# A change to a kernel

A Trainium2 kernel in raw Bass. Each change is traced through the code before it is run; then its result is given, and at the end why.

## The inputs

From the reference program:

~~~python
kernel_name = 'mk_gnn_resnorm_d2_gnn_r8_24be26'
~~~

The reference program's inputs, by name, type and shape:

~~~text
x: float32 [12500, 64]
src: int32 [212500]
dst: int32 [212500]
edge_attr_16: float32 [212500, 16]
L0_gnn_W1: float32 [144, 64]
L0_gnn_b1: float32 [64]
L0_gnn_W2: float32 [144, 64]
L0_gnn_b2: float32 [64]
L0_gnn_W3: float32 [144, 64]
L0_gnn_b3: float32 [64]
L1_gnn_W_edge: float32 [2, 64, 16]
L1_gnn_b_edge: float32 [2, 64]
L1_gnn_W_pre: float32 [2, 64, 192]
L1_gnn_b_pre: float32 [2, 64]
L1_gnn_W_post: float32 [2, 64, 1024]
L1_gnn_b_post: float32 [2, 64]
L1_gnn_W_lin: float32 [2, 64, 64]
L1_gnn_b_lin: float32 [2, 64]
L1_gnn_bn_gamma: float32 [2, 64]
L1_gnn_bn_beta: float32 [2, 64]
~~~

## The kernel

This version passes the check below. Parts that the changes do not touch are left out, as marked.

~~~python
from contextlib import ExitStack
import numpy as np
import concourse.bass as bass
from concourse import mybir
F32 = mybir.dt.float32
I32 = mybir.dt.int32
I16 = mybir.dt.int16
BF16 = mybir.dt.bfloat16
ALU = mybir.AluOpType
ACT = mybir.ActivationFunctionType
AX_X = mybir.AxisListType.X
N, E, D, FE = 12500, 212500, 64, 16
P = 128
G = 8
H = 2
J = G // H
GE = G * P
SLOTS = 4
NG = -(-E // (GE * SLOTS)) * SLOTS
EP = NG * GE
CH = 512
NCH = -(-N // CH)
NP = NCH * CH
assert N + P <= NP
B = CH // P
BLOCKS = -(-N // P)
TURNS = NG // SLOTS
KC = D + FE + 1
RESET = -float(2.0 ** 127)
EPS_LN = 1e-5
EPS_STD = 1e-5
EPS_BN = 1e-5
AVG_LOG = float(np.log(17.0))
LAYERS = 2
def gate(eng):
    eng.nop(nofuse=True)
# ... lines 37 to 44 left out
        sb = lambda name, shape, dt=F32: ctx.enter_context(nc.sbuf_tensor(name + tag, shape, dt))
        ps = lambda name, shape, dt=F32: ctx.enter_context(nc.psum_tensor(name + tag, shape, dt))
        sems = []
        def sem(name):
            sems.append(nc.alloc_semaphore(name + tag))
            return sems[-1]
# ... lines 51 to 59 left out
        sb, ps, sem = chip.scope(ctx)
# ... lines 61 to 64 left out
        rows = sb("rows", [1, 2, NG], I32)
# ... lines 66 to 70 left out
        s_rows = sem("s_rows")
        s_flags = sem("s_flags")
        s_v = sem("s_v")
        s_zero = sem("s_zero")
# ... lines 75 to 78 left out
        block = ctx.enter_context(nc.Block())
# ... lines 80 to 96 left out
        def _(pool):
            pool.iota(chip.ramp[:, :], [[1, P]], base=0, channel_multiplier=0,
                      allow_small_or_imprecise_dtypes=True)
            pool.iota(chip.shifts[:, :], [[-P, NP // P]], base=0, channel_multiplier=0,
                      allow_small_or_imprecise_dtypes=True)
            pool.memset(chip.ident[:, :], 0.0).then_inc(s_zero, 1)
            pool.wait_ge(s_zero, 1)
            pool.affine_select(out=chip.ident[:, :], in_=chip.ident[:, :], compare_op=ALU.not_equal,
                               fill=1.0, base=0, pattern=[[-1, P]], channel_multiplier=1).then_inc(s_pool, 1)
# ... lines 106 to 153 left out
        def _(pe):
            pe.wait_ge(s_row, 1)
            pe.matmul(p_first[:, 0:NG], ones[:, :], wf[:, 4, 1:], start=True, stop=True).then_inc(s_first, 1)
def edge_views(src_pad, g):
    return src_pad[bass.ds(g * GE, GE)].rearrange("(h p j) -> p h j", h=H, p=P)
def build_hot(chip, v, hot, table, entry, beyond=None):
# ... lines 160 to 167 left out
def load_entry(chip, eng, row, entry, low, high):
    return eng.value_load(chip.regs[0:1, row, bass.ds(entry, 1)], min_val=low, max_val=high)
# ... lines 170 to 172 left out
        before = load_entry(chip, eng, 1, entry, 0, NG * NP // P)
        with eng.Fori(1, windows) as n:
            body(n, eng.snap((before + n).with_bounds(min_val=1, max_val=NG * NP // P)))
def finished_blocks(chip, eng, lag, k, body, ready=None):
    bound = lambda at: eng.value_load(chip.blocks[0:1, lag, bass.ds(at, 1)], min_val=0, max_val=BLOCKS)
    low, high = bound(k + 1), bound(k + 2)
    with eng.If(high > low):
        if ready:
            ready()
        with eng.Fori(low, high) as c:
            body(c.with_bounds(min_val=0, max_val=BLOCKS - 1) if hasattr(c, "with_bounds") else c)
def conv_pass(chip, table, src_pad, ea_pad, W, bias, out_rows, relu, first=False):
    nc = chip.nc
    acc = chip.acc
    M = KC if first else D
    with ExitStack() as ctx:
        sb, ps, sem = chip.scope(ctx)
# ... lines 190 to 205 left out
        s_w = sem("s_w")
# ... lines 207 to 211 left out
        s_cnt = sem("s_cnt")
# ... lines 213 to 215 left out
        s_out = sem("s_out")
        scratch = sb("scratch", [1, 3])
# ... lines 218 to 223 left out
        s_added = sem("s_added")
        s_hot_x = sem("s_hot_x")
        s_part_x = sem("s_part_x")
        s_added_x = sem("s_added_x")
        block = ctx.enter_context(nc.Block())
# ... lines 229 to 252 left out
        def _(pool):
            with pool.Fori(0, NG // SLOTS) as k:
                for r in range(SLOTS):
                    pool.wait_ge(s_idx[r], k * 16 + 16)
                    gate(pool)
                    for j in range(G):
                        pool.indirect_dma_start(
                            out=data[:, r, j, 0:D], out_offset=None, in_=table[:, :],
                            in_offset=bass.IndirectOffsetOnAxis(ap=idx[:, r, j:j + 1], axis=0),
                        ).then_inc(s_row[r], 16)
# ... lines 263 to 279 left out
                def summed():
                    e = (k + 1) * SLOTS
                    total = (load_entry(chip, act, 0, e, 1, NP // P)
                             + load_entry(chip, act, 1, e, 0, NG * NP // P))
                    act.wait_ge(s_added, e + SLOTS)
                    act.wait_ge(s_added_x, act.snap(total.with_bounds(min_val=1, max_val=NG * NP // P)))
# ... lines 286 to 322 left out
        def _(v):
            def add(base, n, sums):
                at = v.snap((base + n * P).with_bounds(min_val=0, max_val=NP - P))
# ... lines 326 to 341 left out
            v.memset(acc[0:M, :], 0.0).then_inc(s_added, SLOTS)
            v.memset(scratch[:, 0:1], 0.0).then_inc(s_added_x, 1)
            v.memset(scratch[:, 2:3], 0.0).then_inc(s_h, 1)
            last_k = NG // SLOTS - 1
            build_hot(chip, v, hot[:, 0], chip.dst, 1).then_inc(s_hot, 1)
            def body(k, r, ahead):
# ... lines 348 to 351 left out
            def rows(c):
                v.wait_ge(s_sums, c + 1)
                v.tensor_copy(part_s[:, :], p_sums[:, 0:D + 1]).then_inc(s_cnt, 1)
                v.wait_ge(s_cnt, c + 1)
# ... lines 356 to 362 stand in the diff
                if relu:
                    ins.then_inc(s_pre, 1)
                    v.wait_ge(s_pre, c + 1)
                    ins = v.tensor_scalar(h_row(c), conv[:, :], 0.0, None, ALU.max)
                ins.then_inc(s_h, 1)
            with v.Fori(0, last_k) as k:
                for r in range(SLOTS):
                    body(k, r, True)
# ... lines 371 to 374 left out
def pipeline(eng, *stages):
# ... lines 376 to 378 left out
    def turn(t):
        for lag, body in stages:
            if 0 <= t - lag < NCH:
                body(t - lag, (t - lag) % 2, (t - lag) // 2)
    for t in range(start):
        turn(t)
    with eng.Fori(0, pairs) as k:
        for t in (start, start + 1):
            for lag, body in stages:
                c = t - lag
                body(k * 2 + c, c % 2, k + c // 2)
    for t in range(start + 2 * pairs, NCH + deep):
        turn(t)
def reused(eng, sem, c):
    if not isinstance(c, int):
        eng.wait_ge(sem, c - 1)
    elif c >= 2:
        eng.wait_ge(sem, c - 1)
# ... lines 397 to 450 stand in the diff
    W = NP // P // PIECES
    with ExitStack() as ctx:
        sb, ps, sem = chip.scope(ctx)
        b = sb("b", [P, PIECES * W, D])
        sq = sb("sq", [P, W, D])
        mean = sb("mean", [P, PIECES, W])
        var = sb("var", [P, PIECES, W])
        eps = sb("eps", [P, 1])
# ... lines 459 to 463 left out
        s_out = sem("s_out")
        block = ctx.enter_context(nc.Block())
        view = lambda t, n: t[n * W * P:(n + 1) * W * P, :].rearrange("(c p) f -> p c f", p=P)
        piece = lambda t, n: t[:, n * W:(n + 1) * W, :]
        @block.sync
        def _(sp):
            for n in range(PIECES):
                sp.dma_start(piece(b, n), view(b_rows, n)).then_inc(s_a[n], 16)
                if load is not None:
                    sp.dma_start(piece(a, n), view(load, n)).then_inc(s_a[n], 16)
            for n in range(PIECES):
                sp.wait_ge(s_norm, n + 1)
                sp.dma_start(view(out_rows, n), piece(b, n)).then_inc(s_out, 16)
            sp.wait_ge(s_out, 16 * PIECES)
        @block.scalar
        def _(act):
            for n in range(PIECES):
                act.wait_ge(s_var, n + 1)
                nc.scalar.activation(var[:, n, :], var[:, n, :], ACT.Sqrt, bias=eps[:, 0:1],
                                     scale=1.0 / D).then_inc(s_sd, 1)
        @block.vector
        def _(v):
            steps = [0]
# ... lines 487 to 491 left out
            def finish(n):
# ... lines 493 to 495 left out
                v.tensor_tensor(piece(b, n), piece(a, n), r3, ALU.mult).then_inc(s_norm, 1)
            for n in range(PIECES):
                v.wait_ge(s_a[n], 16 if load is None else 32)
# ... lines 499 to 501 left out
                then(v.tensor_scalar(mean[:, n, :], mean[:, n, :], 1.0 / D, None, ALU.mult))
                m3 = mean[:, n, :].unsqueeze(2).broadcast_to([P, W, D])
                then(v.tensor_tensor(x, x, m3, ALU.subtract))
                then(v.tensor_tensor(sq[:, :, :], x, x, ALU.mult))
                v.tensor_reduce(var[:, n, :], sq[:, :, :], AX_X, ALU.add).then_inc(s_var, 1)
                if n:
                    finish(n - 1)
            finish(PIECES - 1)
# ... lines 510 to 596 stand in the diff
        sb, ps, sem = chip.scope(ctx)
        xin = sb("xin", [P, 2, B, D])
        xt = sb("xt", [D, 2, CH])
        stage = sb("stage", [P, 2, B, D])
        p_x = ps("p_x", [D, 2, CH])
        p_q = ps("p_q", [P, 2, CH])
        s_in = [sem(f"s_in{i}") for i in (0, 1)]
# ... lines 604 to 607 left out
        s_out = [sem(f"s_out{i}") for i in (0, 1)]
        block = ctx.enter_context(nc.Block())
        @block.sync
        def _(sp):
            def load(c, i, n):
                reused(sp, s_turn, c)
                gate(sp)
                sp.dma_start(xin[:, i], rows_of(x_rows, c)).then_inc(s_in[i], 16)
# ... lines 616 to 623 left out
        def _(pe):
            def turn(c, i, n):
                pe.wait_ge(s_in[i], n * 16 + 16)
                reused(pe, s_xt, c)
                gate(pe)
                for b in range(B):
                    t = pe.transpose(p_x[:, i, b * P:(b + 1) * P], xin[:, i, b, :], chip.ident[:, :])
                t.then_inc(s_turn, 1)
# ... lines 632 to 641 left out
        def _(act):
            def evict(c, i, n):
                act.wait_ge(s_turn, c + 1)
                reused(act, s_q, c)
                nc.scalar.copy(xt[:, i, :], p_x[:, i, :]).then_inc(s_xt, 1)
            pipeline(act, (1, evict))
        @block.vector
        def _(v):
            def to_rows(c, i, n):
                v.wait_ge(s_q, c + 1)
                stored(v, s_out[i], c, n)
# ... lines 653 to 659 stand in the diff
        sb, ps, sem = chip.scope(ctx)
        idx = sb("idx", [P, SLOTS, G], I32)
        data = sb("data", [P, SLOTS, G, D])
        feat = sb("feat", [FE, 2, GE])
# ... lines 664 to 666 left out
        reset = sb("reset", [P, 2, GE], BF16)
        run = sb("run", [P, 2, GE])
# ... lines 669 to 674 stand in the diff
        p_back = ps("p_back", [P, GE])
        part = ps("part", [P, 2, 2, P])
# ... lines 677 to 681 left out
        s_t = sem("s_t")
# ... lines 683 to 690 left out
        s_part = sem("s_part")
        s_added = sem("s_added")
# ... lines 693 to 706 stand in the diff
                for r in range(SLOTS):
                    g = k * SLOTS + r
                    sp.wait_ge(s_t, g + 1)
                    sp.dma_start(idx[:, r, :].rearrange("p (h j) -> p h j", h=H),
                                 edge_views(src_pad, g)).then_inc(s_idx[r], 16)
                    sp.wait_ge(s_flag, g + 1)
                    sp.dma_start(feat[:, r % 2, :], ea_t[:, bass.ds(g * GE, GE)]).then_inc(s_edge[r % 2], 16)
# ... lines 714 to 716 left out
        def _(pool):
            with pool.Fori(0, NG // SLOTS) as k:
                for r in range(SLOTS):
                    pool.wait_ge(s_idx[r], k * 16 + 16)
                    gate(pool)
                    for j in range(G):
                        pool.indirect_dma_start(
                            out=data[:, r, j, :], out_offset=None, in_=q_rows[:, :],
                            in_offset=bass.IndirectOffsetOnAxis(ap=idx[:, r, j:j + 1], axis=0),
                        ).then_inc(s_row[r], 16)
        @block.tensor
        def _(pe):
            def front(k, r):
# ... lines 730 to 733 left out
                for j in range(G):
                    at = (j // J) * CH + j % J
# ... lines 736 to 744 left out
            def turn_back(e, par):
# ... lines 746 to 748 left out
                for j in range(G):
                    at = (j // J) * CH + j % J
# ... lines 751 to 762 left out
            def sum_stage(e, slot, turn=None):
# ... lines 764 to 774 left out
                def more(n, x):
# ... lines 776 to 779 left out
                    pe.wait_ge(s_added_x, x + 1)
                    gate(pe)
                further_windows(chip, pe, e, more)
            def body(k, r, has_next):
# ... lines 784 to 786 left out
                def turn():
                    pe.wait_ge(s_split, i + 1)
                    gate(pe)
                    for j in range(G):
                        at = (j // J) * CH + j % J
                        m = pe.transpose(p_turn[:, at:at + CH - J + 1:J],
# ... lines 793 to 802 stand in the diff
                act.wait_ge(s_flag, g + 3)
                act.wait_ge(s_run, g)
                nc.scalar.copy(reset[:, r % 2, :], p_flag[:, :]).then_inc(s_reset, 1)
            def split(g, r):
                act.wait_ge(s_t, g + 1 + SLOTS)
                t = t3[:, r, :, 1, :]
                nc.scalar.mul(t3[:, r, :, 0, :], t, -1.0)
                nc.scalar.activation(t3[:, r, :, 2, :], t, ACT.Square).then_inc(s_split, 1)
            def copy_back(e):
                act.wait_ge(s_back, e + 1)
                nc.scalar.copy(back[:, :, :].rearrange("p j f -> p (j f)"), p_back[:, :]).then_inc(s_bcopy, 1)
            def body(k, r, has_next):
                i = k * SLOTS + r
                if has_next:
                    copy_flags(i + 1, r + 1)
# ... lines 818 to 828 stand in the diff
                g = k * SLOTS + r
                v.wait_ge(s_row[r], k * 16 * G + 16 * G)
                v.wait_ge(s_feat, g + 1)
                v.tensor_tensor(t3[:, r, :, 1, :], data[:, r, :, :],
                                p_feat[:, :].rearrange("p (j f) -> p j f", j=G), ALU.add).then_inc(s_t, 1)
            def add(base, n, x):
                at = v.snap((base + n * P).with_bounds(min_val=0, max_val=NP - P))
                return v.tensor_tensor(acc[:, :, bass.ds(at, P)], acc[:, :, bass.ds(at, P)], part[:, x], ALU.add)
            def finish(e, par):
                base = load_entry(chip, v, 2, e, 0, N)
                v.wait_ge(s_part, e + 1)
                v.wait_ge(s_added, e + 1)
                add(base, 0, 0).then_inc(s_added, 1)
                def more(n, x):
                    v.wait_ge(s_added, e + 2)
                    build_hot(chip, v, hot[:, par, 0], chip.dst, e, n)
                    build_hot(chip, v, hot[:, par, 1], chip.last, e, n).then_inc(s_hot_x, 1)
                    v.wait_ge(s_part_x, x)
                    add(base, n, 1).then_inc(s_added_x, 1)
                    v.wait_ge(s_added_x, x + 1)
                further_windows(chip, v, e, more)
            def body(k, r, has_next):
# ... lines 851 to 854 left out
                build_hot(chip, v, hot[:, r % 2, 1], chip.last, i + 1).then_inc(s_hot, 1)
                v.wait_ge(s_turn, i + 1)
                v.wait_ge(s_reset, i + 2)
                v.wait_ge(s_run, i + 1)
# ... lines 859 to 864 stand in the diff
            v.memset(hot[:, 1], 0.0).then_inc(s_hot, 1)
            v.memset(ones[:, :], 1.0).then_inc(s_ready, 1)
# ... lines 867 to 1028 stand in the diff
    with ExitStack() as ctx:
        sb, ps, sem = chip.scope(ctx)
        c = sb("c", [D, 6])
# ... lines 1032 to 1035 left out
        block = ctx.enter_context(nc.Block())
        @block.vector
        def _(v):
            v.memset(c[:, 5:6], EPS_BN)
            v.tensor_reduce(c[:, 0:1], x, AX_X, ALU.add).then_inc(s_v, 1)
            v.wait_ge(s_v, 1)
            v.tensor_scalar(c[:, 1:2], c[:, 0:1], -1.0 / N, None, ALU.mult).then_inc(s_mean, 1)
# ... lines 1043 to 1050 left out
        def _(act):
            act.wait_ge(s_mean, 1)
            nc.scalar.activation(chip.acc2[0:D, 1, 0:N], x, ACT.Square, bias=c[:, 1:2],
                                 accum_out=c[:, 2:3]).then_inc(s_sq, 1)
            act.wait_ge(s_sq, 1)
            nc.scalar.activation(c[:, 3:4], c[:, 2:3], ACT.Sqrt, bias=c[:, 5:6], scale=1.0 / N).then_inc(s_sd, 1)
def batch_norm_rows(chip, scale, shift, out_rows, next_w=None, q_rows=None):
    nc = chip.nc
    with ExitStack() as ctx:
        sb, ps, sem = chip.scope(ctx)
        xt = sb("xt", [D, 2, CH])
        stage = sb("stage", [P, 2, B, D])
        q_stage = sb("q_stage", [P, 2, B, D])
        p_x = ps("p_x", [P, 2, CH])
# ... lines 1065 to 1070 left out
        s_out = [sem(f"s_out{i}") for i in (0, 1)]
        s_q_out = [sem(f"s_q_out{i}") for i in (0, 1)]
        block = ctx.enter_context(nc.Block())
# ... lines 1074 to 1104 left out
        def _(v):
            def to_rows(c, i, n):
                v.wait_ge(s_turn, c + 1)
                stored(v, s_out[i], c, n)
                v.tensor_copy(stage[:, i, :, :],
                              p_x[:, i, 0:B * D].rearrange("p (b f) -> p b f", b=B)).then_inc(s_stage, 1)
            pipeline(v, (1, to_rows))
        @block.sync
        def _(sp):
            def store(c, i, n):
                sp.wait_ge(s_stage, c + 1)
                gate(sp)
                sp.dma_start(rows_of(out_rows, c), stage[:, i]).then_inc(s_out[i], 16)
                if next_w:
                    sp.wait_ge(s_q_stage, c + 1)
                    gate(sp)
                    sp.dma_start(rows_of(q_rows, c), q_stage[:, i]).then_inc(s_q_out[i], 16)
            pipeline(sp, (2, store))
            for i in (0, 1):
                sp.wait_ge(s_out[i], final_count(i))
                if next_w:
                    sp.wait_ge(s_q_out[i], final_count(i))
def gnn(nc, x_pad, src_pad, dst_pad, ea_pad, ea_t, W1, b1, W2, b2, W3, b3, We, be, Wp, bp, Wo, bo, Wl, bl,
# ... lines 1128 to 1134 stand in the diff
    x2 = nc.dram_tensor("x2_rows", [NP, D], F32, kind="Internal").ap()
    x3 = nc.dram_tensor("x3_rows", [NP, D], F32, kind="Internal").ap()
    q_rows = nc.dram_tensor("q_rows", [NP, D], F32, kind="Internal").ap()
    with ExitStack() as ctx:
        sb, ps, sem = chip.scope(ctx)
        chip.ramp = sb("ramp", [P, P])
        chip.shifts = sb("shifts", [P, NP // P])
        chip.ident = sb("ident", [P, P])
        chip.dst = sb("dst", [P, NG + 1, G])
# ... lines 1144 to 1149 stand in the diff
            pna_weights(chip, w, layer, We, be, Wp, bp, Wo, bo, Wl, bl, bn_g, bn_b)
        with ExitStack() as l0:
# ... lines 1152 to 1160 stand in the diff
        source_table(chip, ws[0], x1, q_rows)
        with ExitStack() as l1:
            sb, ps, sem = chip.scope(l1)
            chip.acc2 = sb("acc2", [P, 2, NP])
# ... lines 1165 to 1172 stand in the diff
            sb, ps, sem = chip.scope(end)
            rows_3 = sb("rows_3", [P, NP // P, D])
            residual_norm(chip, rows_3, x1, out, load=x3)
# ... lines 1176 to 1206 left out
~~~

## The check

Each version is built for the chip and then run in the instruction-level simulator with its race detector on. The run must end, and the outputs must be finite and agree with the reference within bounds. A version can fail by a data race, a semaphore race, a deadlock, NaN or inf, wrong values, a read of memory that it has not written, or a refusal by the build. The simulator fills memory that was never written with NaN and refuses most reads of bytes that still belong to an earlier tile.

## Change 1, to the kernel above

~~~diff
--- before.py
+++ after.py
@@ -356,7 +356,7 @@
                 v.wait_ge(s_conv, c + 1)
                 cnt = part_s[:, D:D + 1]
                 if first:
-                    v.tensor_copy(chip.cnt[:, bass.ds(c, 1)], cnt)
+                    v.tensor_copy(chip.deg[:, 0, bass.ds(c, 1)], cnt)
                 out = conv[:, :] if relu else h_row(c)
                 ins = v.scalar_tensor_tensor(out=out, in0=p_own[:, 0:D], scalar=cnt, in1=part_s[:, 0:D],
                                              op0=ALU.mult, op1=ALU.add)
@@ -397,54 +397,39 @@
 def stored(eng, sem, c, n):
     if not isinstance(c, int) or c >= 2:
         eng.wait_ge(sem, n * 16)
-def spread(row, c, parts):
-    return row[bass.ds(c * CH, CH)].rearrange("(a n) -> a n", a=1).broadcast_to([parts, CH])
 def final_count(i):
     return 16 * ((NCH + 1 - i) // 2)
 def rows_of(t, c):
     return t[bass.ds(c * CH, CH), :].rearrange("(b p) f -> p b f", p=P)
-def degree_rows(chip, rows):
+def degree_scales(chip):
     nc = chip.nc
-    R = NP // P
+    cnt, rden, has, lacks, amp, att = (chip.deg[:, n, :] for n in range(6))
     with ExitStack() as ctx:
         sb, ps, sem = chip.scope(ctx)
-        d = sb("d", [P, 7, R])
+        deg = sb("deg", [P, BLOCKS])
+        log = sb("log", [P, BLOCKS])
+        inv = sb("inv", [P, BLOCKS])
         one = sb("one", [P, 1])
-        s_cnt = sem("s_cnt")
-        s_in = sem("s_in")
         s_deg = sem("s_deg")
         s_log = sem("s_log")
-        s_rows = sem("s_rows")
-        s_out = sem("s_out")
         block = ctx.enter_context(nc.Block())
-        view = lambda n: rows[n].rearrange("(p r) -> p r", p=P)
-        @block.sync
-        def _(sp):
-            sp.dma_start(rows[0].rearrange("(a n) -> a n", a=1), chip.acc[KC - 1:KC, :]).then_inc(s_cnt, 16)
-            sp.wait_ge(s_cnt, 16)
-            sp.dma_start(d[:, 0, :], view(0)).then_inc(s_in, 16)
-            sp.wait_ge(s_rows, 4)
-            for n in range(1, 5):
-                sp.dma_start(view(n), d[:, n, :]).then_inc(s_out, 16)
-            sp.wait_ge(s_out, 64)
         @block.scalar
         def _(act):
             act.wait_ge(s_deg, 2)
-            nc.scalar.activation(d[:, 6, :], d[:, 5, :], ACT.Ln, bias=one[:, 0:1]).then_inc(s_log, 1)
+            nc.scalar.activation(log[:, :], deg[:, :], ACT.Ln, bias=one[:, 0:1]).then_inc(s_log, 1)
         @block.vector
         def _(v):
             v.memset(one[:, :], 1.0).then_inc(s_deg, 1)
-            v.wait_ge(s_in, 16)
-            v.tensor_scalar(d[:, 5, :], d[:, 0, :], 1.0, None, ALU.max).then_inc(s_deg, 1)
-            v.tensor_scalar(d[:, 2, :], d[:, 0, :], 1.0, None, ALU.min).then_inc(s_rows, 1)
+            v.tensor_scalar(deg[:, :], cnt, 1.0, None, ALU.max).then_inc(s_deg, 1)
+            v.tensor_scalar(has, cnt, 1.0, None, ALU.min)
+            v.tensor_scalar(lacks, cnt, 1.0, -1.0, ALU.min, ALU.mult)
             v.wait_ge(s_deg, 2)
-            v.reciprocal(d[:, 1, :], d[:, 5, :]).then_inc(s_rows, 1)
+            v.reciprocal(rden, deg[:, :])
             v.wait_ge(s_log, 1)
-            v.wait_ge(s_rows, 2)
-            v.reciprocal(d[:, 3, :], d[:, 6, :]).then_inc(s_deg, 1)
-            v.tensor_scalar(d[:, 4, :], d[:, 6, :], 1.0 / AVG_LOG, None, ALU.mult).then_inc(s_rows, 1)
+            v.reciprocal(inv[:, :], log[:, :]).then_inc(s_deg, 1)
+            v.tensor_scalar(amp, log[:, :], 1.0 / AVG_LOG, None, ALU.mult)
             v.wait_ge(s_deg, 3)
-            v.tensor_scalar(d[:, 3, :], d[:, 3, :], AVG_LOG, None, ALU.mult).then_inc(s_rows, 1)
+            v.tensor_scalar(att, inv[:, :], AVG_LOG, None, ALU.mult)
 def residual_norm(chip, a, b_rows, out_rows, load=None):
     nc = chip.nc
     PIECES = 4
@@ -510,87 +495,85 @@
 class PnaWeights:
     def __init__(self, sb):
         self.edge = sb("w_edge_feat", [FE, D])
-        self.node = sb("w_node", [D, 2 * D])
-        self.node_bias = sb("w_node_bias", [P, 1])
+        self.node = sb("w_node", [D + 1, D])
         self.source = sb("w_source", [D, D])
-        self.wide = sb("w_wide", [P, 3, P])
-        self.att = sb("w_att", [P, 3, D])
-        self.lin = sb("w_lin", [P, D])
+        self.post = sb("w_post", [P, 3, 3 * D])
         self.post_bias = sb("w_post_bias", [D, 1])
-        self.lin_bias = sb("w_lin_bias", [D, 1])
         self.gamma = sb("w_gamma", [D, 1])
         self.beta = sb("w_beta", [D, 1])
 def pna_weights(chip, w, layer, We, be, Wp, bp, Wo, bo, Wl, bl, bn_g, bn_b):
     nc = chip.nc
-    AGG = 5 * D
     with ExitStack() as ctx:
         sb, ps, sem = chip.scope(ctx)
         wp = sb("wp", [D, 3 * D])
-        wo = sb("wo", [D, 17 * D])
-        wl = sb("wl", [D, 2 * D])
+        wo = sb("wo", [D, 18, D])
+        wl = sb("wl", [D, D])
+        wl_t = sb("wl_t", [D, D])
         we = sb("we", [D, FE])
-        be_c = sb("be_c", [D, 1])
-        bp_c = sb("bp_c", [P, 1])
-        embed = sb("embed", [D, 2 * D])
-        p_t = ps("p_t", [P, 2, 8, D])
+        be_c = sb("be_c", [D + 1, 1])
+        bo_c = sb("bo_c", [D, 1])
+        bl_c = sb("bl_c", [D, 1])
+        embed = sb("embed", [D + 1, D])
+        p_t = ps("p_t", [D, 8, D])
+        p_fold = ps("p_fold", [P, 2, 8, D])
         p_e = ps("p_e", [P, CH])
         s_w = sem("s_w")
         s_t = sem("s_t")
         s_embed = sem("s_embed")
         s_fold = sem("s_fold")
-        s_zero = sem("s_zero")
+        s_one = sem("s_one")
         block = ctx.enter_context(nc.Block())
         col = lambda t: t[layer].rearrange("(f a) -> f a", a=1)
+        theirs = Wo[layer].rearrange("f (b c) -> f b c", c=D)
+        loads = [(wp[:, :], Wp[layer]), (wl[:, :], Wl[layer]), (we[:, :], We[layer]), (be_c[0:D, :], col(be)),
+                 (embed[D:, :], bp[layer].rearrange("(a f) -> a f", a=1)), (bo_c[:, :], col(bo)),
+                 (bl_c[:, :], col(bl)), (w.gamma[:, :], col(bn_g)), (w.beta[:, :], col(bn_b)),
+                 (wo[:, 5, :], theirs[:, 0, :])]
+        loads += [(wo[:, to:18:6, :], theirs[:, of:16:5, :]) for to, of in enumerate((1, 3, 2, 4, 5))]
         @block.sync
         def _(sp):
-            blocks = lambda t: t.rearrange("f (b c) -> f b c", c=D)
-            moved = [(blocks(wo[:, :])[:, to:17:5, :], blocks(Wo[layer])[:, of:16:5, :])
-                     for to, of in ((2, 1), (3, 3), (4, 2), (5, 4), (6, 5))]
-            loads = [(wp[:, :], Wp[layer]), (wo[:, 0:D], Wo[layer][:, 0:D]), (wo[:, D:2 * D], Wo[layer][:, 0:D]),
-                     *moved, (wl[:, 0:D], Wl[layer]),
-                     (wl[:, D:], Wl[layer]), (we[:, :], We[layer]), (be_c[:, :], col(be)),
-                     (bp_c[0:D, :], col(bp)), (bp_c[D:, :], col(bp)), (w.post_bias[:, :], col(bo)),
-                     (w.lin_bias[:, :], col(bl)), (w.gamma[:, :], col(bn_g)), (w.beta[:, :], col(bn_b))]
             for to, of in loads:
                 sp.dma_start(to, of).then_inc(s_w, 16)
-            sp.wait_ge(s_w, 16 * len(loads))
-        cuts = [(wp, 0, D), (wp, D, D), (wp, 2 * D, D), (wo, 0, 2 * D), (wl, 0, 2 * D)]
-        for k in range(3):
-            cuts += [(wo, n * D + k * AGG, m * D) for n, m in ((2, 2), (4, 2), (6, 1))]
-        turned = lambda n, rows: p_t[rows, n // 8, n % 8, :]
-        low, high, both = slice(0, D), slice(D, P), slice(0, P)
+        parts = [(k, m, P if m < 2 or k == 0 else D) for k in range(3) for m in range(3)]
+        folded = lambda n, rows: p_fold[rows, n // 8, n % 8, :]
+        low, high = slice(0, D), slice(D, P)
         @block.tensor
         def _(pe):
-            pe.wait_ge(s_w, 16 * 18)
-            for n, (t, at, m) in enumerate(cuts):
-                last = pe.transpose(turned(n, slice(0, m)), t[:, at:at + m], chip.ident[0:D, 0:D])
-            last.then_inc(s_t, 1)
+            pe.wait_ge(s_w, 16 * len(loads))
+            for n in range(3):
+                pe.transpose(p_t[:, n, :], wp[:, n * D:(n + 1) * D], chip.ident[0:D, 0:D])
+            pe.transpose(p_t[:, 3, :], wl[:, :], chip.ident[0:D, 0:D]).then_inc(s_t, 1)
             pe.wait_ge(s_embed, 1)
-            pe.matmul(p_e[0:FE, 0:D], we[:, :], embed[:, 0:D], start=True, stop=True)
-            pe.matmul(p_e[:, D:D + 1], embed[:, :], be_c[:, :], start=True, stop=True).then_inc(s_fold, 1)
+            pe.wait_ge(s_one, 2)
+            for n, (k, m, rows) in enumerate(parts):
+                at = wo[:, 6 * k + 2 * m:6 * k + 2 * m + rows // D, :].rearrange("f b c -> f (b c)")
+                pe.matmul(folded(n, slice(0, rows)), at, wl_t[:, :], start=True, stop=True)
+            pe.matmul(p_e[0:FE, 0:D], we[:, :], embed[0:D, :], start=True, stop=True)
+            pe.matmul(p_e[0:1, D:2 * D], be_c[:, :], embed[:, :], start=True, stop=True)
+            pe.matmul(p_e[0:D, 2 * D:2 * D + 1], wl_t[:, :], bo_c[:, :], start=True, stop=True).then_inc(s_fold, 1)
         @block.scalar
         def _(act):
             act.wait_ge(s_t, 1)
-            nc.scalar.copy(embed[:, D:], turned(2, low))
-            nc.scalar.copy(embed[:, 0:D], turned(2, low)).then_inc(s_embed, 1)
-            nc.scalar.copy(w.node[:, 0:D], turned(0, low))
-            nc.scalar.copy(w.node[:, D:], turned(0, low))
-            nc.scalar.copy(w.source[:, :], turned(1, low))
-            nc.scalar.copy(w.lin[:, :], turned(4, both))
-            act.wait_ge(s_zero, 1)
-            nc.scalar.copy(w.wide[high, 2, 0:D], turned(3, high))
-            for k in range(3):
-                pair = lambda i: (w.wide[:, i, k * D:k * D + D] if k < 2 else w.att[:, i, :])
-                nc.scalar.copy(pair(0), turned(5 + 3 * k, both))
-                nc.scalar.mul(pair(1)[low], turned(6 + 3 * k, low), -1.0)
-                nc.scalar.copy(pair(1)[high], turned(6 + 3 * k, high))
-                nc.scalar.copy(pair(2)[low], turned(7 + 3 * k, low))
+            nc.scalar.copy(wl_t[:, :], p_t[:, 3, :])
+            nc.scalar.copy(embed[0:D, :], p_t[:, 2, :]).then_inc(s_embed, 1)
+            nc.scalar.copy(w.node[0:D, :], p_t[:, 0, :])
+            nc.scalar.copy(w.source[:, :], p_t[:, 1, :])
             act.wait_ge(s_fold, 1)
+            act.wait_ge(s_one, 2)
+            for n, (k, m, rows) in enumerate(parts):
+                to = lambda half: w.post[half, m, k * D:(k + 1) * D]
+                if m == 1:
+                    nc.scalar.mul(to(low), folded(n, low), -1.0)
+                    nc.scalar.copy(to(high), folded(n, high))
+                else:
+                    nc.scalar.copy(to(slice(0, rows)), folded(n, slice(0, rows)))
             nc.scalar.copy(w.edge[:, :], p_e[0:FE, 0:D])
-            nc.scalar.activation(w.node_bias[:, :], p_e[:, D:D + 1], ACT.Identity, bias=bp_c[:, 0:1])
+            nc.scalar.copy(w.node[D:, :], p_e[0:1, D:2 * D])
+            nc.scalar.activation(w.post_bias[:, :], p_e[0:D, 2 * D:2 * D + 1], ACT.Identity, bias=bl_c[:, 0:1])
         @block.vector
         def _(v):
-            v.memset(w.wide[D:, 2, D:], 0.0).then_inc(s_zero, 1)
+            v.memset(be_c[D:, :], 1.0).then_inc(s_one, 1)
+            v.memset(w.post[D:, 2, D:], 0.0).then_inc(s_one, 1)
 def source_table(chip, w, x_rows, q_rows):
     nc = chip.nc
     with ExitStack() as ctx:
@@ -653,7 +636,7 @@
                 v.tensor_copy(stage[:, i, :, :],
                               p_q[:, i, 0:B * D].rearrange("p (b f) -> p b f", b=B)).then_inc(s_stage, 1)
             pipeline(v, (2, to_rows))
-def pna_pass(chip, w, q_rows, src_pad, ea_t, flags):
+def pna_pass(chip, w, q_rows, x_rows, src_pad, ea_t, flags):
     nc = chip.nc
     acc = chip.acc2
     with ExitStack() as ctx:
@@ -669,6 +652,14 @@
         back = sb("back", [P, G, P])
         hot = sb("hot", [P, 2, 2, G, P])
         scratch = sb("scratch", [1, 8])
+        x_in = sb("x_in", [P, D])
+        x_t = sb("x_t", [D + 1, P])
+        mom = sb("mom", [P, 2, D])
+        sq = sb("sq", [P, D])
+        var = sb("var", [P, D])
+        node = sb("node", [P, D])
+        y = sb("y", [P, 3, D])
+        eps = sb("eps", [P, 1])
         p_feat = ps("p_feat", [P, CH])
         p_flag = ps("p_flag", [P, GE])
         p_turn = ps("p_turn", [P, GE])
@@ -693,14 +684,27 @@
         s_hot_x = sem("s_hot_x")
         s_part_x = sem("s_part_x")
         s_added_x = sem("s_added_x")
+        steps = ("x load x_t node mom sq dvar var sd pn stats stats_t turned post y0 y1 y2 y_t done eps").split()
+        b = {name: sem("s_b_" + name) for name in steps}
+        block_acc = back[:, 0:2, :]
+        stats = back[:, 2:5, :].rearrange("p m (a f) -> p m a f", a=2)
+        stats_t = back[:, 5:8, :]
+        p_acc = p_back[:, 0:2 * P].rearrange("p (a f) -> p a f", a=2)
+        p_x = p_back[0:D, 2 * P:3 * P]
+        p_y = p_back[:, 0:3 * D]
+        p_node = p_back[:, CH:CH + D]
+        p_stats = p_back[:, CH:CH + 3 * P]
+        p_y_t = p_back[0:D, CH:CH + P]
         block = ctx.enter_context(nc.Block())
         last_k = NG // SLOTS - 1
-        def turns(eng, body):
+        def turns(eng, body, nodes, summed=lambda e: None):
             with eng.Fori(0, last_k) as k:
                 for r in range(SLOTS):
                     body(k, r, True)
+                finished_blocks(chip, eng, 1, k, nodes, lambda: summed(k * SLOTS + SLOTS - 1))
             for r in range(SLOTS):
                 body(last_k, r, r < SLOTS - 1)
+            finished_blocks(chip, eng, 1, last_k, nodes, lambda: summed(NG - 1))
         @block.sync
         def _(sp):
             with sp.Fori(0, NG // SLOTS) as k:
@@ -793,10 +797,39 @@
                                          t3[:, r, j, 0:2, :].rearrange("p b f -> p (b f)"), chip.ident[:, :])
                     m.then_inc(s_turn, 1)
                 sum_stage(i, (r + SLOTS - 1) % SLOTS, turn)
+            def nodes(c):
+                pe.wait_ge(b["load"], c + 1)
+                pe.wait_ge(b["x"], c * 16 + 16)
+                gate(pe)
+                pe.transpose(p_x, x_in[:, :], chip.ident[:, :])
+                for a in (0, 1):
+                    m = pe.transpose(p_acc[:, a, :], block_acc[:, a, :], chip.ident[:, :])
+                m.then_inc(b["turned"], 1)
+                pe.wait_ge(b["x_t"], c + 1)
+                gate(pe)
+                pe.matmul(p_node, x_t[:, :], w.node[:, :], start=True, stop=True).then_inc(b["node"], 1)
+                pe.wait_ge(b["stats"], c + 1)
+                pe.wait_ge(b["sd"], c + 1)
+                gate(pe)
+                for m in range(3):
+                    ins = pe.transpose(p_stats[:, m * P:(m + 1) * P],
+                                       stats[:, m].rearrange("p a f -> p (a f)"), chip.ident[:, :])
+                ins.then_inc(b["stats_t"], 1)
+                pe.wait_ge(b["post"], c + 1)
+                gate(pe)
+                for m in range(3):
+                    ins = pe.matmul(p_y, stats_t[:, m, :], w.post[:, m, :], start=(m == 0), stop=(m == 2))
+                ins.then_inc(b["y0"], 1)
+                pe.wait_ge(b["y2"], c + 1)
+                gate(pe)
+                pe.transpose(p_y_t, y[:, 2, :], chip.ident[:, :]).then_inc(b["y_t"], 1)
+                pe.wait_ge(b["done"], c + 2)
+                gate(pe)
             pe.wait_ge(s_ready, 1)
             front(0, 0)
-            turns(pe, body)
+            turns(pe, body, nodes)
             sum_stage(NG, SLOTS - 1)
+            finished_blocks(chip, pe, 1, TURNS, nodes)
         @block.scalar
         def _(act):
             def copy_flags(g, r):
@@ -818,11 +851,39 @@
                 copy_back(i)
                 if has_next:
                     split(i + 1, (r + 1) % SLOTS)
+            def summed(e):
+                total = (load_entry(chip, act, 0, e, 1, NP // P)
+                         + load_entry(chip, act, 1, e, 0, NG * NP // P))
+                act.wait_ge(s_added, e + 2)
+                act.wait_ge(s_added_x, act.snap(total.with_bounds(min_val=1, max_val=NG * NP // P)))
+            def load_x(c):
+                act.dma_start(x_in[:, :], x_rows[bass.ds(c * P, P), :]).then_inc(b["x"], 16)
+            def nodes(c):
+                act.wait_ge(b["done"], c + 1)
+                nc.scalar.copy(block_acc[:, :, :], acc[:, :, bass.ds(c * P, P)]).then_inc(b["load"], 1)
+                act.wait_ge(b["x"], c * 16 + 16)
+                nc.scalar.copy(stats[:, 2, 1, :], x_in[:, :])
+                act.wait_ge(b["turned"], c + 1)
+                nc.scalar.copy(x_t[0:D, :], p_x).then_inc(b["x_t"], 1)
+                act.wait_ge(b["x_t"], c + 1)
+                gate(act)
+                load_x(c + 1)
+                act.wait_ge(b["var"], c + 1)
+                nc.scalar.activation(stats[:, 1, 1, :], var[:, :], ACT.Sqrt, bias=eps[:, 0:1]).then_inc(b["sd"], 1)
+                act.wait_ge(b["stats_t"], c + 1)
+                nc.scalar.copy(stats_t[:, :, :].rearrange("p a n -> p (a n)"), p_stats).then_inc(b["post"], 1)
+                act.wait_ge(b["y_t"], c + 1)
+                gate(act)
+                nc.scalar.activation(acc[0:D, 0, bass.ds(c * P, P)], p_y_t, ACT.Identity,
+                                     bias=w.post_bias[:, 0:1]).then_inc(b["done"], 1)
+            load_x(0)
             act.wait_ge(s_flag, 3)
             nc.scalar.copy(reset[:, 0, :], p_flag[:, :]).then_inc(s_reset, 1)
             split(0, 0)
-            turns(act, body)
+            turns(act, body, nodes, summed)
             copy_back(NG)
+            finished_blocks(chip, act, 1, TURNS, nodes, lambda: summed(NG))
+            act.wait_ge(b["x"], 16 * BLOCKS + 16)
         @block.vector
         def _(v):
             def make_t(k, r):
@@ -859,6 +920,39 @@
                 v.tensor_tensor_scan(run[:, r % 2, :], reset[:, r % 2, :], p_turn[:, :],
                                      run[:, (r + 1) % 2, GE - 1:GE], ALU.add, ALU.max).then_inc(s_run, 1)
                 finish(i, (r + 1) % 2)
+            def nodes(c):
+                deg = lambda n: chip.deg[:, n, bass.ds(c, 1)]
+                cnt, rden, has, lacks, amp, att = (deg(n) for n in range(6))
+                t_sum, t_sum_sq = p_acc[:, 0, 0:D], p_acc[:, 0, D:]
+                neg_min, t_max = p_acc[:, 1, 0:D], p_acc[:, 1, D:]
+                v.wait_ge(b["turned"], c + 1)
+                v.tensor_scalar(mom[:, :, :], p_acc[:, 0, :].rearrange("p (a f) -> p a f", a=2), rden, None,
+                                ALU.mult).then_inc(b["mom"], 1)
+                v.wait_ge(b["mom"], c + 1)
+                v.tensor_tensor(sq[:, :], mom[:, 0, :], mom[:, 0, :], ALU.mult).then_inc(b["sq"], 1)
+                v.wait_ge(b["sq"], c + 1)
+                v.tensor_tensor(sq[:, :], mom[:, 1, :], sq[:, :], ALU.subtract).then_inc(b["dvar"], 1)
+                v.wait_ge(b["dvar"], c + 1)
+                v.tensor_scalar(var[:, :], sq[:, :], 0.0, None, ALU.max).then_inc(b["var"], 1)
+                v.wait_ge(b["node"], c + 1)
+                v.tensor_copy(node[:, :], p_node).then_inc(b["pn"], 1)
+                v.wait_ge(b["pn"], c + 1)
+                for out, scale, t in ((stats[:, 0, 0, :], has, mom[:, 0, :]), (stats[:, 0, 1, :], has, t_max),
+                                      (stats[:, 1, 0, :], lacks, neg_min), (stats[:, 2, 0, :], cnt, t_sum)):
+                    ins = v.scalar_tensor_tensor(out=out, in0=node[:, :], scalar=scale, in1=t,
+                                                 op0=ALU.mult, op1=ALU.add)
+                ins.then_inc(b["stats"], 1)
+                v.wait_ge(b["y0"], c + 1)
+                v.tensor_copy(y[:, 0, :], p_y[:, 0:D]).then_inc(b["y1"], 1)
+                v.wait_ge(b["y1"], c * 2 + 1)
+                v.scalar_tensor_tensor(out=y[:, 1, :], in0=p_y[:, D:2 * D], scalar=amp, in1=y[:, 0, :],
+                                       op0=ALU.mult, op1=ALU.add).then_inc(b["y1"], 1)
+                v.wait_ge(b["y1"], c * 2 + 2)
+                v.scalar_tensor_tensor(out=y[:, 2, :], in0=p_y[:, 2 * D:], scalar=att, in1=y[:, 1, :],
+                                       op0=ALU.mult, op1=ALU.add).then_inc(b["y2"], 1)
+            v.memset(eps[:, :], EPS_STD)
+            v.memset(x_t[D:, :], 1.0)
+            v.memset(scratch[:, 7:8], 0.0).then_inc(b["done"], 1)
             for n, (s, count) in enumerate(((s_t, SLOTS), (s_flag, 2), (s_reset, 1), (s_bcopy, 1), (s_added_x, 1))):
                 v.memset(scratch[:, n:n + 1], 0.0).then_inc(s, count)
             v.memset(t3[:, SLOTS - 1], 0.0)
@@ -867,162 +961,9 @@
             v.memset(run[:, 1, :], 0.0).then_inc(s_run, 1)
             v.memset(acc[:, :, :], 0.0).then_inc(s_added, 1)
             make_t(0, 0)
-            turns(v, body)
+            turns(v, body, nodes)
             finish(NG, 1)
-def pna_nodes(chip, w, x_rows, rows):
-    nc = chip.nc
-    acc = chip.acc2
-    low, high = slice(0, D), slice(D, P)
-    cnt_row, rden_row, has_row, att_row, amp_row = (rows[n] for n in range(5))
-    with ExitStack() as ctx:
-        sb, ps, sem = chip.scope(ctx)
-        xin = sb("xin", [P, 2, B, 2, D])
-        xt = sb("xt", [D, 2, CH])
-        cnt = sb("cnt", [D, 2, CH])
-        rden = sb("rden", [P, 2, CH])
-        has = sb("has", [P, 2, CH])
-        scales = sb("scales", [P, 2, CH])
-        pn = sb("pn", [P, 2, CH])
-        mom = sb("mom", [P, 2, CH])
-        stat_a = sb("stat_a", [P, 2, CH])
-        stat_b = sb("stat_b", [P, 2, CH])
-        stat_c = sb("stat_c", [P, 2, CH])
-        z = sb("z", [P, 2, CH])
-        z2 = sb("z2", [D, 2, CH])
-        eps = sb("eps", [P, 1])
-        p_x = ps("p_x", [P, 2, CH])
-        p_p = ps("p_p", [P, CH])
-        p_wide = ps("p_wide", [P, 2, CH])
-        p_att = ps("p_att", [D, 2, CH])
-        p_lin = ps("p_lin", [D, CH])
-        s_in = [sem(f"s_in{i}") for i in (0, 1)]
-        s_deg = [sem(f"s_deg{i}") for i in (0, 1)]
-        s_sc = [sem(f"s_sc{i}") for i in (0, 1)]
-        names = "turn xt p pn mom sq dv var sd hasp cp stats post z zz lin end eps".split()
-        s = {name: sem("s_" + name) for name in names}
-        block = ctx.enter_context(nc.Block())
-        @block.sync
-        def _(sp):
-            def load(c, i, n):
-                reused(sp, s["turn"], c)
-                gate(sp)
-                for half in (0, 1):
-                    sp.dma_start(xin[:, i, :, half, :], rows_of(x_rows, c)).then_inc(s_in[i], 16)
-                reused(sp, s["cp"], c)
-                gate(sp)
-                sp.dma_start(cnt[:, i, :], spread(cnt_row, c, D)).then_inc(s_in[i], 16)
-                reused(sp, s["stats"], c)
-                gate(sp)
-                sp.dma_start(rden[:, i, :], spread(rden_row, c, P)).then_inc(s_deg[i], 16)
-                sp.dma_start(has[:, i, :], spread(has_row, c, P)).then_inc(s_deg[i], 16)
-            def load_scales(c, i, n):
-                reused(sp, s["zz"], c)
-                gate(sp)
-                sp.dma_start(scales[low, i, :], spread(att_row, c, D)).then_inc(s_sc[i], 16)
-                sp.dma_start(scales[high, i, :], spread(amp_row, c, D)).then_inc(s_sc[i], 16)
-            pipeline(sp, (0, load), (1, load_scales))
-        @block.tensor
-        def _(pe):
-            def turn(c, i, n):
-                pe.wait_ge(s_in[i], n * 48 + 48)
-                reused(pe, s["xt"], c)
-                gate(pe)
-                for b in range(B):
-                    t = pe.transpose(p_x[:, i, b * P:(b + 1) * P],
-                                     xin[:, i, b, :, :].rearrange("p a f -> p (a f)"), chip.ident[:, :])
-                t.then_inc(s["turn"], 1)
-            def node_part(c, i, n):
-                pe.wait_ge(s["xt"], c + 1)
-                if not isinstance(c, int) or c >= 1:
-                    pe.wait_ge(s["pn"], c)
-                gate(pe)
-                pe.matmul(p_p[:, :], w.node[:, :], xt[:, i, :], start=True, stop=True).then_inc(s["p"], 1)
-            def post(c, i, n):
-                pe.wait_ge(s["stats"], c + 1)
-                pe.wait_ge(s["sd"], c + 1)
-                reused(pe, s["z"], c)
-                reused(pe, s["zz"], c)
-                gate(pe)
-                for p_out, ws, ks in ((p_wide, w.wide, (P, P, P)), (p_att, w.att, (P, P, D))):
-                    for m, (stat, rows_in) in enumerate(zip((stat_a, stat_b, stat_c), ks)):
-                        t = pe.matmul(p_out[:, i, :], ws[0:rows_in, m, :], stat[0:rows_in, i, :],
-                                      start=(m == 0), stop=(m == 2))
-                t.then_inc(s["post"], 1)
-            def linear(c, i, n):
-                pe.wait_ge(s["z"], c + 1)
-                pe.wait_ge(s["zz"], c + 1)
-                if not isinstance(c, int) or c >= 1:
-                    pe.wait_ge(s["end"], c)
-                gate(pe)
-                pe.matmul(p_lin[:, :], w.lin[:, :], z[:, i, :], start=True, stop=False)
-                pe.matmul(p_lin[:, :], w.lin[low, :], z2[:, i, :], start=False, stop=True).then_inc(s["lin"], 1)
-            pipeline(pe, (2, node_part), (3, post), (4, linear), (1, turn))
-        @block.scalar
-        def _(act):
-            def moments(c, i, n):
-                act.wait_ge(s["mom"], c + 1)
-                reused(act, s["post"], c)
-                nc.scalar.activation(stat_b[high, i, :], mom[low, i, :], ACT.Square).then_inc(s["sq"], 1)
-            def node_part(c, i, n):
-                act.wait_ge(s["p"], c + 1)
-                reused(act, s["stats"], c)
-                nc.scalar.activation(pn[:, i, :], p_p[:, :], ACT.Identity,
-                                     bias=w.node_bias[:, 0:1]).then_inc(s["pn"], 1)
-            def deviation(c, i, n):
-                act.wait_ge(s["var"], c + 1)
-                nc.scalar.activation(stat_b[high, i, :], stat_b[high, i, :], ACT.Sqrt,
-                                     bias=eps[high, 0:1]).then_inc(s["sd"], 1)
-            def bias(c, i, n):
-                act.wait_ge(s["post"], c + 1)
-                reused(act, s["lin"], c)
-                nc.scalar.activation(z[low, i, :], p_wide[low, i, :], ACT.Identity,
-                                     bias=w.post_bias[:, 0:1]).then_inc(s["z"], 1)
-            def features(c, i, n):
-                act.wait_ge(s["turn"], c + 1)
-                reused(act, s["post"], c)
-                nc.scalar.copy(stat_c[high, i, :], p_x[high, i, :])
-                nc.scalar.copy(xt[:, i, :], p_x[low, i, :]).then_inc(s["xt"], 1)
-            def result(c, i, n):
-                act.wait_ge(s["lin"], c + 1)
-                nc.scalar.activation(acc[low, 0, bass.ds(c * CH, CH)], p_lin[:, :], ACT.Identity,
-                                     bias=w.lin_bias[:, 0:1]).then_inc(s["end"], 1)
-            act.wait_ge(s["eps"], 1)
-            pipeline(act, (2, node_part), (1, features), (2, moments), (2, deviation), (3, bias), (4, result))
-        @block.vector
-        def _(v):
-            span = lambda c: bass.ds(c * CH, CH)
-            def moments(c, i, n):
-                v.wait_ge(s_deg[i], n * 32 + 32)
-                reused(v, s["stats"], c)
-                v.tensor_tensor(mom[:, i, :], acc[:, 0, span(c)], rden[:, i, :], ALU.mult).then_inc(s["mom"], 1)
-            def variance(c, i, n):
-                v.wait_ge(s["sq"], c + 1)
-                v.scalar_tensor_tensor(out=stat_b[high, i, :], in0=stat_b[high, i, :], scalar=-1.0,
-                                       in1=mom[high, i, :], op0=ALU.mult, op1=ALU.add).then_inc(s["dv"], 1)
-                v.wait_ge(s["dv"], c + 1)
-                v.tensor_scalar(stat_b[high, i, :], stat_b[high, i, :], 0.0, None, ALU.max).then_inc(s["var"], 1)
-            def stats(c, i, n):
-                v.wait_ge(s["pn"], c + 1)
-                reused(v, s["post"], c)
-                v.wait_ge(s_deg[i], n * 32 + 32)
-                v.wait_ge(s_in[i], n * 48 + 48)
-                v.tensor_tensor(has[:, i, :], has[:, i, :], pn[:, i, :], ALU.mult).then_inc(s["hasp"], 1)
-                v.tensor_tensor(stat_c[low, i, :], cnt[:, i, :], pn[low, i, :], ALU.mult).then_inc(s["cp"], 1)
-                v.wait_ge(s["hasp"], c + 1)
-                v.tensor_tensor(stat_a[low, i, :], has[low, i, :], mom[low, i, :], ALU.add)
-                v.tensor_tensor(stat_a[high, i, :], has[high, i, :], acc[high, 1, span(c)], ALU.add)
-                v.tensor_tensor(stat_b[low, i, :], acc[low, 1, span(c)], has[low, i, :], ALU.subtract)
-                v.wait_ge(s["cp"], c + 1)
-                v.tensor_tensor(stat_c[low, i, :], stat_c[low, i, :], acc[low, 0, span(c)], ALU.add)\
-                 .then_inc(s["stats"], 1)
-            def scale(c, i, n):
-                v.wait_ge(s["post"], c + 1)
-                v.wait_ge(s_sc[i], n * 32 + 32)
-                reused(v, s["lin"], c)
-                v.tensor_tensor(z[high, i, :], scales[high, i, :], p_wide[high, i, :], ALU.mult)
-                v.tensor_tensor(z2[:, i, :], scales[low, i, :], p_att[:, i, :], ALU.mult).then_inc(s["zz"], 1)
-            v.memset(eps[:, :], EPS_STD).then_inc(s["eps"], 1)
-            pipeline(v, (1, moments), (2, variance), (2, stats), (3, scale))
+            finished_blocks(chip, v, 1, TURNS, nodes)
 def batch_norm_stats(chip, w, scale, shift):
     nc = chip.nc
     x = chip.acc2[0:D, 0, 0:N]
@@ -1128,7 +1069,6 @@
         bn_g, bn_b, out):
     chip = Chip(nc)
     flags = nc.dram_tensor("flags", [EP], BF16, kind="Internal").ap()
-    rows = nc.dram_tensor("node_rows", [5, NP], F32, kind="Internal").ap()
     h1 = nc.dram_tensor("h1_rows", [BLOCKS * P, D], F32, kind="Internal").ap()
     h2 = nc.dram_tensor("h2_rows", [BLOCKS * P, D], F32, kind="Internal").ap()
     x1 = nc.dram_tensor("x1_rows", [NP, D], F32, kind="Internal").ap()
@@ -1144,6 +1084,7 @@
         chip.last = sb("last", [P, NG + 1, G])
         chip.regs = sb("regs", [1, 3, NG + 1], I32)
         chip.blocks = sb("blocks", [1, 2, TURNS + 3], I32)
+        chip.deg = sb("deg", [P, 6, BLOCKS])
         prepare(chip, dst_pad, flags)
         ws = [PnaWeights(chip.scope(ctx)[0]) for _ in range(LAYERS)]
         for layer, w in enumerate(ws):
@@ -1152,9 +1093,8 @@
             sb, ps, sem = chip.scope(l0)
             chip.acc = sb("acc", [P, NP])
             chip.h = sb("h", [P, NP // P, D])
-            chip.cnt = sb("cnt", [P, BLOCKS])
             conv_pass(chip, x_pad, src_pad, ea_pad, W1, b1, h1, True, first=True)
-            degree_rows(chip, rows)
+            degree_scales(chip)
             conv_pass(chip, h1, src_pad, ea_pad, W2, b2, h2, True)
             conv_pass(chip, h2, src_pad, ea_pad, W3, b3, None, False)
             residual_norm(chip, chip.h, x_pad, x1)
@@ -1165,8 +1105,7 @@
             scale = sb("scale", [D, 1])
             shift = sb("shift", [D, 1])
             for w, next_w, x_rows, y_rows in ((ws[0], ws[1], x1, x2), (ws[1], None, x2, x3)):
-                pna_pass(chip, w, q_rows, src_pad, ea_t, flags)
-                pna_nodes(chip, w, x_rows, rows)
+                pna_pass(chip, w, q_rows, x_rows, src_pad, ea_t, flags)
                 batch_norm_stats(chip, w, scale, shift)
                 batch_norm_rows(chip, scale, shift, y_rows, next_w, q_rows)
         with ExitStack() as end:
~~~

### Trace

1. Hunks in order.
 - The conv `rows` copy writes `chip.deg[:, 0, c]` instead of `chip.cnt`.
 - `degree_rows` and its DRAM trips become `degree_scales`, with all six rows in `chip.deg`.
 - `PnaWeights` and `pna_weights` fold Wl into Wo: `wo` [64,18,64], `w.post` [128,3,192], `w.node` [65,64], PSUM `p_t`, `p_fold`, `p_e`, semaphore `s_one`.
 - `pna_pass` takes `x_rows`, eight small buffers, twenty semaphores, and views over `back` and `p_back`.
 - `turns` gains `finished_blocks`; `nodes` is added on PE, ACT and DVE; `pna_nodes` goes.
 - `gnn` allocates `chip.deg` [128,6,98] and drops `rows` and `chip.cnt`.

2. Degrees. Does every column of `chip.deg[:, 0]` have a writer? `rows(c)` covers finished blocks 0..97, since BLOCKS = ceil(12500/128) = 98, and column count equals BLOCKS. In `degree_scales`, `deg` comes with `s_deg` 2, before the reciprocal and the Ln. `log` is behind `s_log`. `inv` is behind `s_deg` 3. The argument of Ln is at least 2, so its reciprocal is finite. `lacks` is min(cnt,1) times -1, which is -has. No same-engine result is read without its wait.

3. Weight loads. There are 10 + 5 = 15 DMAs, and PE waits `16 * len(loads)`, the full count. Slices `to:18:6` and `of:16:5` each have three entries: for of=5 they are 5, 10, 15. Slots per k are mean, max, min, std, sum at 6k..6k+4; slot 5 holds the x block. The parts use 6k+2m: m=2, k=0 takes slots 4 and 5, while k=1,2 take only 10 and 16. Slots 11 and 17 are never loaded and never read.

4. Fold algebra. `matmul(folded, at, wl_t)` gives at.T @ wl_t, with f contracted on 64 partitions: input by output, as a stationary-transposed product requires. The nine results of 64 columns fill bank 0 (n=0..7) and n=8 in bank 1. Each is a single start/stop matmul, so clearing the bank's bits loses no partial sum. `w.post[D:, 2, D:]` gets zeros and `s_one` reaches 2 before PE or ACT proceed. The m=1 low half is negated and meets `lacks*node + neg_min` = -min. Signs agree.

5. Biases. `be_c[D:]` is 1 and `embed[D:]` is bp, so the K=65 product gives be·embed + bp, placed in `w.node[D:]`. `x_t[D:]` is memset to 1 before the DVE increment of `done`, which ACT waits for before `load`; PE follows `load`. `wl_t.T @ bo + bl` is the bias after folding. Start partitions are 0 and 64, which are quadrant starts.

6. Is PSUM enough? `p_feat` 1 bank, `p_flag` 2, `p_turn` 2, `p_back` 2, `part` 1: eight banks, with no new tensor. `pna_weights` takes 1+2+1.

7. SBUF in the second phase. Known bytes per partition: acc2 102400; deg 2352; dst and last 13376; ramp, shifts, ident 1424; regs and blocks 2948; weights about 6200; pass buffers idx 128, data 8192, feat 8192, t3 24576 if three fields, reset 4096, run 8192, back 4096, hot 16384, scratch 32, new ones 2820. The sum is about 205400 against about 212800. The declarations at 664-666 are left out, so the exact total cannot be formed. A flag row of 4096 would still fit. This remains a modest risk.

8. Reuse of `back`. ACT writes `block_acc` over `back[:, 0:2]`. Can PE still be reading it? `summed(e)` waits `s_added >= e+2`. The initial memset gives 1 and finish(0..e) gives e+1 more, and finish(e) waits `s_part`. For k=0, e=3 needs 5. Further windows are covered by `s_added_x >= windows + before`, which starts at 1. For the last call e=NG=208 needs 210, reached after finish(208). DVE writes `stats` only after `turned`, behind PE and that same ACT wait.

9. Reuse of `p_back`. ACT's `copy_back(i)` comes before `load` on its in-order queue, and PE waits `load`. The next turn-back write comes after PE's `done >= c+2`; initial 1 plus one per block. The body of `turn_back` and its place are left out. `s_back`, `copy_back(e)` and `sum_stage(e)` all carry e, so no earlier turn-back is indicated.

10. One block, c=0. ACT waits done 1, increments load to 1. PE waits x 16, transposes, turned 1. ACT x_t 1; PE node 1; DVE mom, sq, dvar, var, pn, stats; ACT sd; PE stats_t; ACT post; PE y0; DVE y1 to 1, then 2, y2; PE y_t; ACT done 2. For c=50, y1 waits are 101 and 102, x is 816. At c=97 the x load reads rows 12544..12671 of 12800, and the tail waits 16*99, matching 99 loads. No cycle appears.

11. `x_in` overwrite. The next load follows `x_t`. PE's x transpose precedes `turned`; ACT's copy into `stats[:, 2, 1]` precedes `x_t` on the same engine. Only one x DMA is in flight, so the sole semaphore is not ambiguous.

12. PSUM neighbours. Bank A holds p_acc 0:256, p_x 256:384, later p_y 0:192; bank B holds p_node, p_stats, p_y_t. `p_y` is written after `post`, behind `stats`, so DVE has finished p_acc. `p_stats` follows the reading of p_node. `p_y_t` follows `post`, hence ACT's reading of p_stats. One pair stays open: after `turned`, ACT's `copy(x_t, p_x)` and DVE's `tensor_scalar(mom, p_acc)` both read bank A on quadrants 0 and 1, with no order. The Trainium skill's PSUM page counts reads against reads as collisions on silicon. No bytes overlap and neither access writes; whether the detector flags such a pair is not settled by the printed code.

13. Operands. `scalar_tensor_tensor` takes `node` or `y` from SBUF, so at most one PSUM input. No GpSimd or DMA touches PSUM. In `nodes`, DVE's per-partition scalars are [128,1] fp32.

14. `acc` blocks. ACT replaces `acc[0:D, 0]` of a finished block. `load_entry` rows and `chip.blocks` lag 1 are built in lines left out. The lag matches entries up to 4k+3, and TURNS+3 entries suffice for index TURNS+2. Columns from 12544 keep finite sums; batch statistics use only 0:N.

15. Values. Node rows: y0 + amp·y1 + att·y2, with k=0,1,2 in the same scaler order as the removed wide low, wide high and att paths. The x term enters once, at k=0.

16. Weighing. No certain fault was found. The riskiest new access is the reuse of `back` and `p_back`, closed by `act.wait_ge(s_added, e + 2)` and `pe.wait_ge(b["done"], c + 2)`. The remaining doubts are the unordered ACT and DVE reads of one bank, then the SBUF total. The forecast is a pass, with a bank conflict as the main alternative.

Verdict before the run: it passes the check (chance of passing: 69 in 100).

### Result

The version failed with a data race.

~~~text
PsumBankConflict: PSUM bank conflict (core 0): DVE READ(p_back_15) and the earlier Activation READ(p_back_15) both use PSUM bank 5, partitions 0-31, and nothing orders them: the earlier instruction is Activation instruction #986 and engine DVE is only synchronized with Activation instructions through #984.
Prior Instruction I-7832 : ACT TensorCopy wait:S[s_b_turned_15]>=R[Activation_tmp_7815] out=[dt.float32@x_t_15_set:[[128, 64], [1, 128]]] in=[dt.float32@p_back_15_set+256:[[1024, 64], [1, 128]]]  update:S[s_b_x_t_15]++1
Current Instruction I-8947 : DVE TensorScalarPtr out=[dt.float32@mom_15_set:[[128, 128], [1, 128]]] in=[dt.float32@p_back_15_set:[[1024, 128], [1, 128]], dt.float32@deg_1_set:R[DVE_tmp_8952][[588, 128], [1, 1]]] op0=AluOpType.mult reverse0=False op1=AluOpType.bypass reverse1=False apply_transpose=False is_tensor_scalar_addr=False is_scalar_tensor_tensor=False is_tensor_tensor_scan=False negate_second_output=False  update:S[s_b_mom_15]++1
~~~

## Trying a fix

Step 12 found this pair: I-7832 is ACT's copy of p_x into x_t, I-8947 DVE's mom product from p_acc, both in bank 5. DVE is synchronized only through Activation #984, not #986. DVE must also wait for the x_t increment that the copy already makes.

~~~diff
--- before.py
+++ after.py
@@ -927,4 +927,5 @@
                 neg_min, t_max = p_acc[:, 1, 0:D], p_acc[:, 1, D:]
                 v.wait_ge(b["turned"], c + 1)
+                v.wait_ge(b["x_t"], c + 1)
                 v.tensor_scalar(mom[:, :, :], p_acc[:, 0, :].rearrange("p (a f) -> p a f", a=2), rden, None,
                                 ALU.mult).then_inc(b["mom"], 1)
~~~

ACT raises x_t to c + 1 when the copy completes, so the mom read follows it. ACT reaches that copy without needing mom, var or stats of block c, so no cycle forms. All x_t increments come from ACT in order, and block c + 1 follows done of block c. The later p_back reads are already chained by node, stats, stats_t, post, y0, y2 and y_t. Left-out lines of the turn-back and untested final values remain the main risk. Chance of passing: 84 in 100.

The patched version passed the check.

The run confirms that `v.wait_ge(b["x_t"], c + 1)` was the missing order: the version passes, and no second fault shows; the patched version was not run on a chip. The patch cures the fault. It gives up any overlap of the `mom` product with ACT's copy of `p_x`, which two engines' reads of one bank and quadrant could not safely have. The wait on `turned` stays, though the new wait implies it.

## Why change 1 failed

The deciding rule is on the Trainium skill's PSUM page: two engines may not use one bank and quadrant at once, even when both read and the columns differ. The page measured such overlapping reads as an error with mostly wrong data, so a chip is harmed when the two reads overlap. Before the change, `p_x` was a tensor of its own that only ACT read, and DVE took its moments from `acc` in SBUF.

The trace in hindsight. Step 12 found the exact pair and even gave the page's statement that reads against reads collide. It then added that "No bytes overlap and neither access writes", and left the detector's view as unsettled. The page guards PSUM by bank × quadrant, not by address. With the missing wait that was enough to forecast a failure.

Step 16 is false in saying "No certain fault was found". The missing order does not depend on schedule: every block runs both reads after the same `turned` count, and in the failing version DVE awaits no ACT increment in between. Ranking the pair as a mere alternative produced the forecast of a pass.

The recounts hold: 98 blocks, `s_added` 5 and 210, x counts 816 and 16*99, eight banks, and about 205400 bytes. The doubt over SBUF space in step 7 led to no failure. The patched version passed with the reuse of `back` and `p_back` that steps 8 and 9 examined left as it was.

To carry over. When one PSUM tensor is cut into views for several uses, compute each view's 2 KiB bank and quadrants. Require an order, by a direct wait or a chain of waits, between any accesses by two of PE, ACT and DVE that share both, even two reads of different columns released by the same semaphore count.
